# A change to a kernel

A Trainium2 kernel in raw Bass. Each change is traced through the code before it is run; then its result is given, and at the end why.

## The inputs

From the reference program:

~~~python
kernel_name = 'mk_xattn_ffn_d1_seqx_r8_256f14'
~~~

The reference program's inputs, by name, type and shape:

~~~text
x: float32 [8, 128, 256]
ctx_2048: float32 [8, 128, 256]
mask_BxS2_bk0: bool [8, 128]
L0_ffn_wa: float32 [256, 16]
L0_ffn_rg: float32 [16, 256, 128]
L0_ffn_rgb: float32 [16, 128]
L0_ffn_rw1: float32 [16, 256, 128]
L0_ffn_rb1: float32 [16, 128]
L0_ffn_rw2: float32 [16, 128, 256]
L0_ffn_rb2: float32 [16, 256]
L0_ffn_sg: float32 [2, 256, 128]
L0_ffn_sgb: float32 [2, 128]
L0_ffn_sw1: float32 [2, 256, 128]
L0_ffn_sb1: float32 [2, 128]
L0_ffn_sw2: float32 [2, 128, 256]
L0_ffn_sb2: float32 [2, 256]
~~~

## The kernel

This version passes the check below. Lines that stand in the diff are not repeated here, as marked.

~~~python
from contextlib import ExitStack
import concourse.bass as bass
from concourse import mybir
# ... lines 4 to 9 stand in the diff
EPS = 1e-5
NEG = -1e30
def xattn_moe(nc, x, ctx_mem, mask, wa, rg, rgb, rw1, rb1, rw2, rb2, sg, sgb, sw1, sb1, sw2, sb2, out):
    T, S, D = x.shape
    E, _, F = rg.shape
    SH = sg.shape[0]
    EA = E + SH
    KC = D // P
# ... lines 18 to 26 stand in the diff
        def sb(name, shape, dt=F32):
            return stack.enter_context(nc.sbuf_tensor(name, shape, dt))
        def sem(name):
            return stack.enter_context(nc.semaphore(name))
        bank = [stack.enter_context(nc.psum_tensor(f"bank{i}", [P, 512], F32)) for i in range(8)]
        ident = sb("ident", [P, P])
        power = sb("power", [P, T])
        ones_row = sb("ones_row", [1, P])
        expert_no = sb("expert_no", [P, T, E])
        xs = sb("xs", [P, T, D])
        mem = sb("mem", [P, T, D])
        mask_row = sb("mask_row", [1, T * P], U8)
        wa_sb = sb("wa_sb", [P, KC, E])
        bias_rows = sb("bias_rows", [2 * EA, F])
        b2_rows = sb("b2_rows", [EA, D])
        shut_row = sb("shut_row", [1, T * P])
        any_row = sb("any_row", [1, T])
        any_open = sb("any_open", [P, T])
        stats = sb("stats", [P, T, 6])
        mean_var = sb("mean_var", [P, T, 2])
        var_eps = sb("var_eps", [P, T])
        rstd = sb("rstd", [P, T])
        xn = sb("xn", [P, T, D])
        xm_t = sb("xm_t", [P, T, 4, P])
        row_max = sb("row_max", [P, T])
        neg_max = sb("neg_max", [P, T])
        probs = sb("probs", [P, T, P])
        prob_sum = sb("prob_sum", [P, T])
        prob_inv = sb("prob_inv", [P, T])
        prob_scale = sb("prob_scale", [P, T])
        probs_t = sb("probs_t", [P, T, P])
        acc = sb("acc", [P, T, D])
        stats2 = sb("stats2", [P, T, 6])
        mean_var2 = sb("mean_var2", [P, T, 2])
        var_eps2 = sb("var_eps2", [P, T])
        rstd2 = sb("rstd2", [P, T])
        hn = sb("hn", [P, T, D])
        hn_t = sb("hn_t", [P, KC, T * P])
        logits = sb("logits", [P, T, E])
        hit = sb("hit", [P, T, E])
        place = sb("place", [P, T, E])
        best = sb("best", [P, 2, T])
        best_no = sb("best_no", [P, 2, T])
        chosen = sb("chosen", [P, 2, T, E])
        rest = sb("rest", [P, T, E])
        exp_neg = sb("exp_neg", [P, 2, T])
        one_plus = sb("one_plus", [P, 2, T])
        gate_sum = sb("gate_sum", [P, T])
        gate_inv = sb("gate_inv", [P, T])
        share = sb("share", [P, 2, T])
        part = sb("part", [P, 2, T, E])
# ... lines 78 to 87 stand in the diff
        consts = sem("consts")
        power_made = sem("power_made")
        eps_made = sem("eps_made")
        eps2_made = sem("eps2_made")
        x_in = [sem("x_in0"), sem("x_in1")]
        mem_in = [sem("mem_in0"), sem("mem_in1")]
        mask_in = sem("mask_in")
        small_in = sem("small_in")
        w_in = [sem("w_in0"), sem("w_in1")]
        out_done = sem("out_done")
        shut_made = sem("shut_made")
        any_summed = sem("any_summed")
        any_made = sem("any_made")
        stat_made = sem("stat_made")
        aggr_made = sem("aggr_made")
        rstd_made = sem("rstd_made")
        xn_made = sem("xn_made")
        xm_turned = sem("xm_turned")
        xm_copied = sem("xm_copied")
        scores_made = sem("scores_made")
        max_made = sem("max_made")
        neg_made = sem("neg_made")
        probs_made = sem("probs_made")
        probs_turned = sem("probs_turned")
        probs_copied = sem("probs_copied")
        inv_made = sem("inv_made")
        scale_made = sem("scale_made")
        read_made = sem("read_made")
        h_made = sem("h_made")
        stat2_made = sem("stat2_made")
        aggr2_made = sem("aggr2_made")
        rstd2_made = sem("rstd2_made")
        hn_made = sem("hn_made")
        hn_turned = sem("hn_turned")
        hn_copied = sem("hn_copied")
        logits_made = sem("logits_made")
        route = sem("route")
        gate_exp = sem("gate_exp")
        combine_made = sem("combine_made")
        combine_turned = sem("combine_turned")
        combine_copied = sem("combine_copied")
        bias_turned = sem("bias_turned")
        bias_copied = sem("bias_copied")
# ... lines 131 to 137 stand in the diff
        y_made = sem("y_made")
        down_made = sem("down_made")
        down_added = sem("down_added")
        block = stack.enter_context(nc.Block())
        @block.sync
        def _(sp):
            for g, (a, b) in enumerate(((0, FIRST), (FIRST, T))):
                sp.dma_start(xs[:, a:b, :], x[a:b].rearrange("t p d -> p t d")).then_inc(x_in[g], 16)
                sp.dma_start(mem[:, a:b, :], ctx_mem[a:b].rearrange("t p d -> p t d")).then_inc(mem_in[g], 16)
                if g == 0:
                    sp.dma_start(mask_row[:, :], mask.rearrange("(o t) m -> o (t m)", o=1)).then_inc(mask_in, 16)
            sp.dma_start(wa_sb[:, :, :], wa.rearrange("(c p) e -> p c e", p=P)).then_inc(small_in, 16)
            for row, src in ((0, rgb), (E, sgb), (EA, rb1), (EA + E, sb1)):
                sp.dma_start(bias_rows[row:row + src.shape[0], :], src).then_inc(small_in, 16)
            sp.dma_start(b2_rows[0:E, :], rb2).then_inc(small_in, 16)
            sp.dma_start(b2_rows[E:EA, :], sb2).then_inc(small_in, 16)
            def load_expert(j, g, w1, w2):
                sp.dma_start(wg[:, j, :, :], g.rearrange("o (c p) f -> p (o c) f", p=P)).then_inc(w_in[j], 16)
                sp.dma_start(wu[:, j, :, :], w1.rearrange("o (c p) f -> p (o c) f", p=P)).then_inc(w_in[j], 16)
# ... lines 157 to 172 stand in the diff
                               pattern=[[-1, P]], channel_multiplier=1).then_inc(consts, 1)
            pool.memset(ones_row[:, :], 1.0).then_inc(consts, 1)
# ... lines 175 to 180 stand in the diff
                pool.wait_ge(mv_sem, b)
                pool.tensor_scalar(ve[:, a:b], mv[:, a:b, 1], EPS, None, ALU.add).then_inc(ve_sem, 1)
                pool.wait_ge(ve_sem, 1 if a == 0 else 2)
                pool.tensor_tensor(rs[:, a:b], ve[:, a:b], power[:, a:b], ALU.pow).then_inc(rs_sem, 1)
            for a, b in ((0, FIRST), (FIRST, T)):
                inverse_deviation(mean_var, var_eps, rstd, aggr_made, eps_made, rstd_made, a, b)
            inverse_deviation(mean_var2, var_eps2, rstd2, aggr2_made, eps2_made, rstd2_made, 0, T)
# ... lines 188 to 196 stand in the diff
                if t == 0:
                    pe.wait_ge(mem_in[0], 16)
                if t == FIRST:
                    pe.wait_ge(mem_in[1], 16)
                if t >= 2:
                    pe.wait_ge(xm_copied, t - 1)
                for c in range(KC):
                    pe.transpose(bank[t % 2][:, (KC + c) * P:(KC + c + 1) * P], mem[:, t, c * P:(c + 1) * P],
                                 ident[:, :])
                pe.wait_ge(xn_made, t + 1)
                for c in range(KC):
                    mm = pe.transpose(bank[t % 2][:, c * P:(c + 1) * P], xn[:, t, c * P:(c + 1) * P], ident[:, :])
                mm.then_inc(xm_turned, 1)
            for t in range(T):
                pe.wait_ge(xm_copied, t + 1)
                if t >= 2:
                    pe.wait_ge(probs_made, t - 1)
                for c in range(KC):
                    pe.matmul(bank[2 + t % 2][:, 0:P], xm_t[:, t, c, :], xm_t[:, t, KC + c, :],
                              start=(c == 0), stop=False)
                pe.matmul(bank[2 + t % 2][:, 0:P], ones_row[:, :], shut_row[:, t * P:(t + 1) * P],
                          start=False, stop=True).then_inc(scores_made, 1)
            for t in range(T):
                pe.wait_ge(probs_made, t + 1)
                if t >= 2:
                    pe.wait_ge(probs_copied, t - 1)
                pe.transpose(bank[4 + t % 2][:, 0:P], probs[:, t, :], ident[:, :]).then_inc(probs_turned, 1)
            pe.wait_ge(any_made, 1)
            for t in range(T):
                pe.wait_ge(probs_copied, t + 1)
                if t >= 2:
                    pe.wait_ge(h_made, t - 1)
                pe.matmul(bank[6 + t % 2][:, 0:D], probs_t[:, t, :], mem[:, t, :],
                          start=True, stop=True).then_inc(read_made, 1)
            pe.wait_ge(small_in, 7 * 16)
            pe.transpose(bank[4][:, 0:2 * EA], bias_rows[:, :], ident[0:2 * EA, 0:2 * EA]).then_inc(bias_turned, 1)
            for t in range(T):
                pe.wait_ge(hn_made, t + 1)
                if t >= 2:
                    pe.wait_ge(hn_copied, t - 1)
                for c in range(KC):
                    mm = pe.transpose(bank[t % 2][:, c * P:(c + 1) * P], hn[:, t, c * P:(c + 1) * P], ident[:, :])
                mm.then_inc(hn_turned, 1)
# ... lines 240 to 293 stand in the diff
        @block.scalar
        def _(act):
            def copy_inputs(t, j):
                act.wait_ge(xm_turned, t + 1)
                act.copy(xm_t[:, t, :, :], bank[j][:, :]).then_inc(xm_copied, 1)
            each_tile(copy_inputs)
            def exp_scores(t, j):
                act.wait_ge(neg_made, t + 1)
                act.activation(probs[:, t, :], bank[2 + j][:, 0:P], ACT.Exp,
                               bias=neg_max[:, t:t + 1], scale=SCALE,
                               accum_out=prob_sum[:, t:t + 1]).then_inc(probs_made, 1)
            each_tile(exp_scores)
            def copy_probs(t, j):
                act.wait_ge(probs_turned, t + 1)
                act.copy(probs_t[:, t, :], bank[4 + j][:, 0:P]).then_inc(probs_copied, 1)
            each_tile(copy_probs)
            act.wait_ge(bias_turned, 1)
            act.copy(bias_t[:, :], bank[4][:, 0:2 * EA]).then_inc(bias_copied, 1)
            def copy_hn(t, j):
                act.wait_ge(hn_turned, t + 1)
                act.copy(hn_t[:, :, t * P:(t + 1) * P],
                         bank[j][:, 0:D].rearrange("p (c s) -> p c s", c=KC)).then_inc(hn_copied, 1)
            each_tile(copy_hn)
            act.wait_ge(route, ROUTE_BEST)
            act.activation(exp_neg[:, :, :], best[:, :, :], ACT.Exp, scale=-1.0).then_inc(gate_exp, 1)
# ... lines 319 to 340 stand in the diff
            dve.tensor_scalar(shut_row[:, :], mask_row[:, :], -NEG / SCALE, NEG / SCALE,
                              ALU.mult, ALU.add).then_inc(shut_made, 1)
            dve.tensor_reduce(any_row[:, :], mask_row[:, :].rearrange("o (t m) -> o t m", t=T), AX.X,
                              ALU.max).then_inc(shut_made, 1)
            def layernorm(src, st, mv, rs, dst, st_sem, mv_sem, rs_sem, dst_sem, a, b, before=None):
                def moments(t, j):
                    if before is not None:
                        before(t, j)
                    dve.bn_stats(st[:, t, :], src[:, t, :]).then_inc(st_sem, 1)
                    dve.wait_ge(st_sem, t + 1)
                    dve.bn_aggr(mv[:, t, :], st[:, t, :]).then_inc(mv_sem, 1)
                each_tile(moments, a, b)
                dve.wait_ge(rs_sem, 1 if a == 0 else 2)
                def normalise(t, j):
                    dve.tensor_scalar(dst[:, t, :], src[:, t, :],
                                      mv[:, t, 0:1], rs[:, t:t + 1],
                                      ALU.subtract, ALU.mult).then_inc(dst_sem, 1)
                each_tile(normalise, a, b)
            for g, (a, b) in enumerate(((0, FIRST), (FIRST, T))):
                dve.wait_ge(x_in[g], 16)
                layernorm(xs, stats, mean_var, rstd, xn, stat_made, aggr_made, rstd_made, xn_made, a, b)
            dve.wait_ge(any_summed, 1)
            dve.tensor_copy(any_open[:, :], bank[7][:, 0:T]).then_inc(any_made, 1)
            def maxima(t, j):
                dve.wait_ge(scores_made, t + 1)
                dve.tensor_reduce(row_max[:, t:t + 1], bank[2 + j][:, 0:P], AX.X, ALU.max).then_inc(max_made, 1)
                dve.wait_ge(max_made, t + 1)
                dve.tensor_scalar(neg_max[:, t:t + 1], row_max[:, t:t + 1], -SCALE, None,
                                  ALU.mult).then_inc(neg_made, 1)
            each_tile(maxima)
            dve.wait_ge(probs_made, T)
            dve.reciprocal(prob_inv[:, :], prob_sum[:, :]).then_inc(inv_made, 1)
            dve.wait_ge(inv_made, 1)
            dve.wait_ge(any_made, 1)
            dve.tensor_tensor(prob_scale[:, :], prob_inv[:, :], any_open[:, :], ALU.mult).then_inc(scale_made, 1)
            dve.wait_ge(scale_made, 1)
            def add_readout(t, j):
                dve.wait_ge(read_made, t + 1)
                dve.scalar_tensor_tensor(out=acc[:, t, :], in0=bank[6 + j][:, 0:D],
                                         scalar=prob_scale[:, t:t + 1], in1=xs[:, t, :],
                                         op0=ALU.mult, op1=ALU.add).then_inc(h_made, 1)
                dve.wait_ge(h_made, t + 1)
            layernorm(acc, stats2, mean_var2, rstd2, hn, stat2_made, aggr2_made, rstd2_made, hn_made, 0, T,
                      before=add_readout)
            step = [0]
            def routed(ins):
                step[0] += 1
# ... lines 388 to 396 stand in the diff
                routed(dve.tensor_reduce(best[:, k, :], src[:, :, :], AX.X, ALU.max))
                dve.wait_ge(route, step[0])
                routed(dve.tensor_tensor(hit[:, :, :], src[:, :, :], over_experts(best[:, k, :]), ALU.is_lt))
                dve.wait_ge(route, step[0])
                routed(dve.scalar_tensor_tensor(out=place[:, :, :], in0=hit[:, :, :], scalar=float(E),
                                                in1=expert_no[:, :, :], op0=ALU.mult, op1=ALU.add))
                dve.wait_ge(route, step[0])
                routed(dve.tensor_reduce(best_no[:, k, :], place[:, :, :], AX.X, ALU.min))
                dve.wait_ge(route, step[0])
                routed(dve.tensor_tensor(chosen[:, k, :, :], expert_no[:, :, :], over_experts(best_no[:, k, :]),
                                         ALU.is_equal))
                dve.wait_ge(route, step[0])
                if k == 0:
                    routed(dve.scalar_tensor_tensor(out=rest[:, :, :], in0=chosen[:, 0, :, :], scalar=-3e38,
# ... lines 411 to 416 stand in the diff
            routed(dve.reciprocal(exp_neg[:, :, :], one_plus[:, :, :]))
            dve.wait_ge(route, step[0])
            routed(dve.tensor_tensor(gate_sum[:, :], exp_neg[:, 0, :], exp_neg[:, 1, :], ALU.add))
            dve.wait_ge(route, step[0])
            routed(dve.reciprocal(gate_inv[:, :], gate_sum[:, :]))
            dve.wait_ge(route, step[0])
            for k in range(2):
                routed(dve.tensor_tensor(share[:, k, :], exp_neg[:, k, :], gate_inv[:, :], ALU.mult))
            dve.wait_ge(route, step[0])
            for k in range(2):
                routed(dve.tensor_tensor(part[:, k, :, :], chosen[:, k, :, :], over_experts(share[:, k, :]),
                                         ALU.mult))
            dve.wait_ge(route, step[0])
            dve.tensor_tensor(combine[:, :, 0:E], part[:, 0, :, :], part[:, 1, :, :],
# ... lines 431 to 465 stand in the diff
_OUTS = [((8, 128, 256), "float32")]
def kernel(**inputs):
    import numpy as _np
    import concourse.bacc as _bacc
    from concourse import mybir as _mybir
    from concourse.bass_utils import run_bass_kernel_spmd as _run
    nc = _bacc.Bacc("TRN2", target_bir_lowering=False, num_devices=1)
    arrays, args = {}, []
    for name in _INS:
        a = _np.ascontiguousarray(inputs[name])
        arrays[f"in_{name}_dram"] = a
        args.append(nc.dram_tensor(f"in_{name}_dram", a.shape, _mybir.dt.from_np(a.dtype), kind="ExternalInput").ap())
    for i, (shape, dtype) in enumerate(_OUTS):
        dt = _mybir.dt.from_np(_np.dtype(dtype))
        args.append(nc.dram_tensor(f"out_{i}_dram", shape, dt, kind="ExternalOutput").ap())
    xattn_moe(nc, *args)
    r = _run(nc, [arrays], core_ids=[0])
    got = tuple(r.results[0][f"out_{i}_dram"] for i in range(len(_OUTS)))
    return got[0]
~~~

## The check

Each version is built for the chip and then run in the instruction-level simulator with its race detector on. The run must end, and the outputs must be finite and agree with the reference within bounds. A version can fail by a data race, a semaphore race, a deadlock, NaN or inf, wrong values, a read of memory that it has not written, or a refusal by the build. The simulator fills memory that was never written with NaN and refuses most reads of bytes that still belong to an earlier tile.

## Change 1, to the kernel above

~~~diff
--- before.py
+++ after.py
@@ -4,6 +4,9 @@
 P = 128
 F32 = mybir.dt.float32
 U8 = mybir.dt.uint8
+I32 = mybir.dt.int32
+U32 = mybir.dt.uint32
+BF16 = mybir.dt.bfloat16
 ALU = mybir.AluOpType
 ACT = mybir.ActivationFunctionType
 AX = mybir.AxisListType
@@ -18,9 +21,17 @@
     HALF = T * P // 2
     SCALE = float(D) ** -0.5
     FIRST = 2
+    K = 2
+    SLOT_READ = 5
+    CONSTS = 10
+    ROUTED_LOADS = 5 * E // 4 + 2
     ROUTE_BEST = 12
-    def col_of(e):
-        return E + e if isinstance(e, int) else e - SH
+    NT = K * T + E - 1
+    RING = 4
+    LAST_LAG = 3
+    PEELED = 7
+    TURNS = (NT - PEELED) // RING
+    assert NT == PEELED + RING * TURNS
     assert S == P and F == P and D == 2 * P and SH == 2 and E % 2 == 0
     stack = ExitStack()
     with stack:
@@ -78,10 +89,41 @@
         combine = sb("combine", [P, T, EA])
         combine_t = sb("combine_t", [EA, T * P])
         bias_t = sb("bias_t", [P, 2 * EA])
-        bias_now = sb("bias_now", [P, 2])
-        wg = sb("wg", [P, 2, KC, F])
-        wu = sb("wu", [P, 2, KC, F])
-        wd = sb("wd", [P, 2, D])
+        wg = sb("wg", [P, SH, KC, F])
+        wu = sb("wu", [P, SH, KC, F])
+        wd = sb("wd", [P, SH, D])
+        before = sb("before", [P, P])
+        ones = sb("ones", [P, P])
+        fill_mark = sb("fill_mark", [P, E, T])
+        lower = sb("lower", [P, E, E])
+        tile_no = sb("tile_no", [1, NT, E])
+        taken = sb("taken", [P, T, E])
+        fills = sb("fills", [P, E, T])
+        tiles = sb("tiles", [P, E])
+        tiles_before = sb("tiles_before", [P, E, E])
+        base = sb("base", [P, E])
+        end = sb("end", [1, E])
+        past = sb("past", [1, NT, E])
+        tile_expert_f = sb("tile_expert_f", [1, NT])
+        tile_expert = sb("tile_expert", [1, NT], I32)
+        slot_of = sb("slot_of", [P, T, E])
+        slot_part = sb("slot_part", [P, K, T, E])
+        slot_f = sb("slot_f", [P, K, T])
+        slot = sb("slot", [P, K, T], U32)
+        zeros = sb("zeros", [P, D])
+        w_gu = sb("w_gu", [P, KC, E, 2 * F])
+        w_d = sb("w_d", [P, E, D])
+        bias_gu = sb("bias_gu", [P, E, 2 * F])
+        slots_in = sb("slots_in", [P, RING, D])
+        slots_t = sb("slots_t", [P, 2, KC, P])
+        biased = sb("biased", [P, 2, 2 * F])
+        r_gated = sb("r_gated", [P, 2, F])
+        r_y = sb("r_y", [P, 2, F])
+        r_yt = sb("r_yt", [P, 2, P])
+        r_out = sb("r_out", [P, RING, D])
+        picked = xm_t[:, :, :, :].rearrange("p t (k c) s -> p k t (c s)", k=K)
+        slots_dram = nc.dram_tensor("slots_dram", [NT * P, D], F32).ap()
+        expert_out_dram = nc.dram_tensor("expert_out_dram", [NT * P, D], F32).ap()
         gated = sb("gated", [P, 2, HALF])
         y_t = sb("y_t", [P, 2, HALF])
         ident_made = sem("ident_made")
@@ -131,7 +173,29 @@
         hn_added = sem("hn_added")
         b2_made = sem("b2_made")
         b2_added = sem("b2_added")
-        bias_picked = sem("bias_picked")
+        zeros_made = sem("zeros_made")
+        slots_cleared = sem("slots_cleared")
+        routed_in = sem("routed_in")
+        taken_made = sem("taken_made")
+        ranks_made = sem("ranks_made")
+        slot_step = sem("slot_step")
+        slot_made = sem("slot_made")
+        tile_expert_made = sem("tile_expert_made")
+        slots_sent = sem("slots_sent")
+        slots_read = [sem(f"slots_read{j}") for j in range(RING)]
+        slots_turned = sem("slots_turned")
+        slots_copied = sem("slots_copied")
+        r_up_made = sem("r_up_made")
+        r_biased = sem("r_biased")
+        r_gelu_made = sem("r_gelu_made")
+        r_y_made = sem("r_y_made")
+        r_y_turned = sem("r_y_turned")
+        r_y_copied = sem("r_y_copied")
+        r_down_made = sem("r_down_made")
+        r_out_copied = sem("r_out_copied")
+        r_out_sent = [sem(f"r_out_sent{j}") for j in range(RING)]
+        picked_in = [sem(f"picked_in{i}") for i in range(K * T)]
+        picked_added = sem("picked_added")
         gate_made = sem("gate_made")
         up_made = sem("up_made")
         gelu_made = sem("gelu_made")
@@ -157,16 +221,50 @@
                 sp.dma_start(wd[:, j, :], w2.rearrange("o f d -> f (o d)")).then_inc(w_in[j], 16)
             for j in range(SH):
                 load_expert(j, sg[j:j + 1], sw1[j:j + 1], sw2[j:j + 1])
-            with sp.Fori(0, E // 2) as n:
-                for j in range(2):
-                    sp.wait_ge(down_made, 8 * n + 4 * (j + 1))
-                    e = bass.ds(2 * n + j, 1)
-                    load_expert(j, rg[e], rw1[e], rw2[e])
-            sp.wait_ge(down_added, 8 * EA)
-            sp.dma_start(out.rearrange("t p d -> p t d"), acc[:, :, :]).then_inc(out_done, 16)
-            sp.wait_ge(out_done, 16)
+            sp.wait_ge(zeros_made, 1)
+            sp.dma_start(slots_dram.rearrange("(i p) d -> p i d", p=P),
+                         zeros[:, :].rearrange("p (o d) -> p o d", o=1).broadcast_to([P, NT, D])).then_inc(slots_cleared, 16)
+            for e in range(0, E, 4):
+                for c in range(KC):
+                    sp.dma_start(w_gu[:, c, e:e + 4, 0:F],
+                                 rg[e:e + 4, c * P:(c + 1) * P, :].rearrange("e p f -> p e f")).then_inc(routed_in, 16)
+                    sp.dma_start(w_gu[:, c, e:e + 4, F:2 * F],
+                                 rw1[e:e + 4, c * P:(c + 1) * P, :].rearrange("e p f -> p e f")).then_inc(routed_in, 16)
+                sp.dma_start(w_d[:, e:e + 4, :], rw2[e:e + 4].rearrange("e f d -> f e d")).then_inc(routed_in, 16)
+            for half, src in enumerate((rgb, rb1)):
+                sp.dma_start(bias_gu[:, :, half * F:(half + 1) * F],
+                             src.rearrange("(o e) f -> o e f", o=1).broadcast_to([P, E, F])).then_inc(routed_in, 16)
+            def read_slots(n, c):
+                t = RING * n + c
+                sp.dma_start(slots_in[:, c % RING, :],
+                             slots_dram[bass.ds(t * P, P), :]).then_inc(slots_read[c % RING], 16)
+            def send_out(n, c):
+                t = RING * n + c
+                sp.wait_ge(r_out_copied, t + 1)
+                sp.dma_start(expert_out_dram[bass.ds(t * P, P), :],
+                             r_out[:, c % RING, :]).then_inc(r_out_sent[c % RING], 16)
+            def step(n, c):
+                sp.wait_ge(slots_turned, RING * n + c + 1)
+                read_slots(n, c + RING)
+                send_out(n, c - LAST_LAG)
+            sp.wait_ge(slots_sent, 16 * K * T)
+            for c in range(RING):
+                read_slots(0, c)
+            for c in range(LAST_LAG):
+                sp.wait_ge(slots_turned, c + 1)
+                read_slots(0, c + RING)
+            with sp.Fori(0, (NT - PEELED) // RING) as n:
+                for c in range(LAST_LAG, LAST_LAG + RING):
+                    step(n, c)
+            for c in range(NT - PEELED, NT):
+                send_out(0, c)
+            for t in range(T):
+                sp.wait_ge(picked_added, K * (t + 1))
+                sp.dma_start(out[t], acc[:, t, :]).then_inc(out_done, 16)
+            sp.wait_ge(out_done, 16 * T)
         @block.gpsimd
         def _(pool):
+            pool.memset(zeros[:, :], 0.0).then_inc(zeros_made, 1)
             pool.memset(ident[:, :], 0.0).then_inc(ident_made, 1)
             pool.wait_ge(ident_made, 1)
             pool.affine_select(out=ident[:, :], in_=ident[:, :], compare_op=ALU.not_equal, fill=1.0, base=0,
@@ -175,6 +273,18 @@
             pool.iota(expert_no[:, :, :], pattern=[[0, T], [1, E]], base=0, channel_multiplier=0,
                       allow_small_or_imprecise_dtypes=True).then_inc(consts, 1)
             pool.memset(combine[:, :, E:EA], 1.0).then_inc(consts, 1)
+            pool.memset(ones[:, :], 1.0).then_inc(consts, 1)
+            pool.wait_ge(consts, 5)
+            pool.affine_select(out=before[:, :], in_=ones[:, :], compare_op=ALU.is_gt, fill=0.0, base=0,
+                               pattern=[[1, P]], channel_multiplier=-1).then_inc(consts, 1)
+            pool.iota(fill_mark[:, :, :], pattern=[[0, E], [P, T]], base=0, channel_multiplier=0,
+                      allow_small_or_imprecise_dtypes=True).then_inc(consts, 1)
+            pool.memset(lower[:, :, :], 1.0).then_inc(consts, 1)
+            pool.iota(tile_no[:, :, :], pattern=[[1, NT], [0, E]], base=0, channel_multiplier=0,
+                      allow_small_or_imprecise_dtypes=True).then_inc(consts, 1)
+            pool.wait_ge(consts, 9)
+            pool.affine_select(out=lower[:, :, :], in_=lower[:, :, :], compare_op=ALU.is_gt, fill=0.0, base=0,
+                               pattern=[[1, E], [-1, E]], channel_multiplier=0).then_inc(consts, 1)
             pool.memset(power[:, :], -0.5).then_inc(power_made, 1)
             pool.wait_ge(power_made, 1)
             def inverse_deviation(mv, ve, rs, mv_sem, ve_sem, rs_sem, a, b):
@@ -188,9 +298,24 @@
             for t in range(T):
                 pool.wait_ge(hn_made, t + 1)
                 pool.tensor_tensor(acc[:, t, :], acc[:, t, :], hn[:, t, :], ALU.add).then_inc(hn_added, 1)
+            pool.wait_ge(slots_cleared, 16)
+            pool.wait_ge(slot_made, 1)
+            for t in range(T):
+                for k in range(K):
+                    pool.indirect_dma_start(
+                        out=slots_dram[:, :], out_offset=bass.IndirectOffsetOnAxis(ap=slot[:, k, t:t + 1], axis=0),
+                        in_=hn[:, t, :], in_offset=None).then_inc(slots_sent, 16)
+            for j in range(RING):
+                pool.wait_ge(r_out_sent[j], 16 * len(range(j, NT, RING)))
+            for t in range(T):
+                for k in range(K):
+                    pool.indirect_dma_start(
+                        out=picked[:, k, t, :], out_offset=None, in_=expert_out_dram[:, :],
+                        in_offset=bass.IndirectOffsetOnAxis(ap=slot[:, k, t:t + 1], axis=0)
+                    ).then_inc(picked_in[K * t + k], 16)
         @block.tensor
         def _(pe):
-            pe.wait_ge(consts, 4)
+            pe.wait_ge(consts, CONSTS)
             pe.wait_ge(shut_made, 2)
             pe.matmul(bank[7][:, 0:T], ones_row[:, :], any_row[:, :], start=True, stop=True).then_inc(any_summed, 1)
             for t in range(T):
@@ -240,54 +365,129 @@
             for t in range(T):
                 pe.wait_ge(hn_copied, t + 1)
                 for c in range(KC):
-                    mm = pe.matmul(bank[2][:, t * E:(t + 1) * E], hn_t[:, c, t * P:(t + 1) * P], wa_sb[:, c, :],
+                    mm = pe.matmul(bank[6][:, t * E:(t + 1) * E], hn_t[:, c, t * P:(t + 1) * P], wa_sb[:, c, :],
                                    start=(c == 0), stop=(c == KC - 1))
             mm.then_inc(logits_made, 1)
-            pe.wait_ge(combine_made, 2)
-            pe.wait_ge(bias_copied, 1)
-            for t in range(T):
-                mm = pe.transpose(bank[4 + t // 4][0:EA, (t % 4) * P:(t % 4 + 1) * P], combine[:, t, :], ident[:, :])
-            mm.then_inc(combine_turned, 1)
-            pe.wait_ge(combine_copied, 2)
-            for t in range(T):
-                if t >= 4:
-                    pe.wait_ge(b2_added, t - 3)
-                pe.matmul(bank[4 + t % 4][:, 0:D], combine_t[:, t * P:(t + 1) * P], b2_rows[:, :],
-                          start=True, stop=True).then_inc(b2_made, 1)
-            def expert(n, j, first):
-                e = 2 * n + j
-                pe.wait_ge(w_in[j], 48 * (n + 1))
-                for h in range(2):
-                    if not first:
-                        pe.wait_ge(gelu_made, 2 * (e - 1) + h + 1)
-                    for c in range(KC):
-                        mm = pe.matmul(bank[h][:, :], wg[:, j, c, :], hn_t[:, c, h * HALF:(h + 1) * HALF],
-                                       start=(c == 0), stop=(c == KC - 1))
-                    mm.then_inc(gate_made, 1)
-                    if not first:
-                        pe.wait_ge(y_made, 2 * (e - 1) + h + 1)
-                    for c in range(KC):
-                        mm = pe.matmul(bank[2 + h][:, :], wu[:, j, c, :], hn_t[:, c, h * HALF:(h + 1) * HALF],
-                                       start=(c == 0), stop=(c == KC - 1))
-                    mm.then_inc(up_made, 1)
+            def combine_biases():
+                pe.wait_ge(combine_made, 2)
+                for t in range(T):
+                    mm = pe.transpose(bank[4 + t // 4][0:EA, (t % 4) * P:(t % 4 + 1) * P], combine[:, t, :],
+                                      ident[:, :])
+                mm.then_inc(combine_turned, 1)
+                pe.wait_ge(combine_copied, 2)
+                for t in range(T):
+                    if t >= 4:
+                        pe.wait_ge(b2_added, t - 3)
+                    pe.matmul(bank[4 + t % 4][:, 0:D], combine_t[:, t * P:(t + 1) * P], b2_rows[:, :],
+                              start=True, stop=True).then_inc(b2_made, 1)
+            def ranks():
+                pe.wait_ge(taken_made, 1)
+                pe.matmul(bank[7][:, 0:T * E], before[:, :], taken[:, :, :], start=True, stop=False,
+                          skip_group_check=True)
+                for t in range(T):
+                    mm = pe.matmul(bank[7][:, (t + 1) * E:(T + 1) * E], ones[:, :],
+                                   taken[:, t:t + 1, :].broadcast_to([P, T - t, E]),
+                                   start=False, stop=(t == T - 1), skip_group_check=True)
+                mm.then_inc(ranks_made, 1)
+            def shared_up(e, h):
+                if e:
+                    pe.wait_ge(gelu_made, 2 * (e - 1) + h + 1)
+                for c in range(KC):
+                    mm = pe.matmul(bank[h][:, :], wg[:, e, c, :], hn_t[:, c, h * HALF:(h + 1) * HALF],
+                                   start=(c == 0), stop=(c == KC - 1))
+                mm.then_inc(gate_made, 1)
+                if e:
+                    pe.wait_ge(y_made, 2 * (e - 1) + h + 1)
+                for c in range(KC):
+                    mm = pe.matmul(bank[2 + h][:, :], wu[:, e, c, :], hn_t[:, c, h * HALF:(h + 1) * HALF],
+                                   start=(c == 0), stop=(c == KC - 1))
+                mm.then_inc(up_made, 1)
+            def shared_down(e):
                 for t in range(T):
                     q, r = t // (T // 2), t % (T // 2)
                     if r == 0:
                         pe.wait_ge(y_made, 2 * e + q + 1)
                     if t % 2 == 0:
-                        if first:
+                        if e == 0:
                             pe.wait_ge(b2_added, T)
                         else:
                             pe.wait_ge(down_added, 8 * (e - 1) + t + 2)
                     mm = pe.matmul(bank[4 + t // 2][:, (t % 2) * D:(t % 2 + 1) * D],
-                                   y_t[:, q, r * P:(r + 1) * P], wd[:, j, :], start=True, stop=True)
+                                   y_t[:, q, r * P:(r + 1) * P], wd[:, e, :], start=True, stop=True)
                     if t % 2:
                         mm.then_inc(down_made, 1)
-            for j in range(SH):
-                expert(0, j, j == 0)
-            with pe.Fori(1, EA // 2) as n:
-                for j in range(2):
-                    expert(n, j, False)
+            pe.wait_ge(w_in[0], 48)
+            shared_up(0, 0)
+            ranks()
+            shared_up(0, 1)
+            pe.wait_ge(bias_copied, 1)
+            pe.wait_ge(slot_step, SLOT_READ)
+            combine_biases()
+            shared_down(0)
+            pe.wait_ge(w_in[1], 48)
+            shared_up(1, 0)
+            shared_up(1, 1)
+            shared_down(1)
+            def turn_slots(n, c):
+                t = RING * n + c
+                pe.wait_ge(slots_read[c % RING], 16 * (n + c // RING + 1))
+                if isinstance(t, int) and t < 2:
+                    pe.wait_ge(gelu_made, 2 * SH)
+                else:
+                    pe.wait_ge(slots_copied, t - 1)
+                for k in range(KC):
+                    mm = pe.transpose(bank[c % 2][:, k * P:(k + 1) * P], slots_in[:, c % RING, k * P:(k + 1) * P],
+                                      ident[:, :])
+                mm.then_inc(slots_turned, 1)
+            def routed_up(n, c, e):
+                t = RING * n + c
+                pe.wait_ge(slots_copied, t + 1)
+                if isinstance(t, int) and t < 2:
+                    pe.wait_ge(y_made, 2 * SH)
+                else:
+                    pe.wait_ge(r_biased, t - 1)
+                for k in range(KC):
+                    mm = pe.matmul(bank[2 + c % 2][:, 0:2 * F], slots_t[:, c % 2, k, :],
+                                   w_gu[:, k, bass.ds(e, 1), :], start=(k == 0), stop=(k == KC - 1))
+                mm.then_inc(r_up_made, 1)
+            def routed_down(n, c, e):
+                t = RING * n + c
+                pe.wait_ge(r_y_copied, t + 1)
+                if isinstance(t, int) and t < 2:
+                    pe.wait_ge(down_added, T * SH)
+                else:
+                    pe.wait_ge(r_out_copied, t - 1)
+                pe.matmul(bank[6 + c % 2][:, 0:D], r_yt[:, c % 2, :], w_d[:, bass.ds(e, 1), :],
+                          start=True, stop=True).then_inc(r_down_made, 1)
+            def turn_y(n, c):
+                t = RING * n + c
+                pe.wait_ge(r_y_made, t + 1)
+                if isinstance(t, int) and t < 2:
+                    pe.wait_ge(down_added, T * SH)
+                else:
+                    pe.wait_ge(r_y_copied, t - 1)
+                pe.transpose(bank[4 + c % 2][:, 0:P], r_y[:, c % 2, :], ident[:, :]).then_inc(r_y_turned, 1)
+            def expert_of(n, c):
+                return pe.value_load(tile_expert[0:1, bass.ds(RING * n + c, 1)], min_val=0, max_val=E - 1)
+            def step(n, c):
+                s = c if isinstance(n, int) else None
+                if s is None or s < NT:
+                    turn_slots(n, c)
+                if s is None or 1 <= s < NT + 1:
+                    routed_up(n, c - 1, expert_of(n, c - 1))
+                if s is None or s >= LAST_LAG:
+                    routed_down(n, c - LAST_LAG, expert_of(n, c - LAST_LAG))
+                if s is None or 2 <= s < NT + 2:
+                    turn_y(n, c - 2)
+            pe.wait_ge(tile_expert_made, 1)
+            pe.wait_ge(routed_in, 16 * ROUTED_LOADS)
+            for c in range(PEELED):
+                step(0, c)
+            with pe.Fori(0, TURNS) as n:
+                for c in range(PEELED, PEELED + RING):
+                    step(n, c)
+            for c in range(NT, NT + LAST_LAG):
+                step(0, c)
         def each_tile(step, first=0, last=T):
             for t in range(first, last):
                 step(t, t % 2)
@@ -319,22 +519,46 @@
             act.wait_ge(combine_turned, 1)
             for q in range(2):
                 act.copy(combine_t[:, q * HALF:(q + 1) * HALF], bank[4 + q][0:EA, :]).then_inc(combine_copied, 1)
-            def expert(n, j, first):
-                e = 2 * n + j
-                act.wait_ge(gelu_made, 2 * e)
-                act.copy(bias_now[:, j:j + 1], bias_t[:, bass.ds(col_of(e), 1)]).then_inc(bias_picked, 1)
+            for e in range(SH):
                 for h in range(2):
-                    act.wait_ge(bias_picked, e + 1)
                     act.wait_ge(gate_made, 2 * e + h + 1)
-                    if not first:
+                    if e:
                         act.wait_ge(y_made, 2 * (e - 1) + h + 1)
                     act.activation(gated[:, h, :], bank[h][:, :], ACT.Gelu,
-                                   bias=bias_now[:, j:j + 1]).then_inc(gelu_made, 1)
-            for j in range(SH):
-                expert(0, j, j == 0)
-            with act.Fori(1, EA // 2) as n:
-                for j in range(2):
-                    expert(n, j, False)
+                                   bias=bias_t[:, E + e:E + e + 1]).then_inc(gelu_made, 1)
+            def copy_slots(n, c):
+                t = RING * n + c
+                act.wait_ge(slots_turned, t + 1)
+                if not isinstance(t, int) or t >= 2:
+                    act.wait_ge(r_up_made, t - 1)
+                act.copy(slots_t[:, c % 2, :, :], bank[c % 2][:, 0:D]).then_inc(slots_copied, 1)
+            def routed_gelu(n, c):
+                t = RING * n + c
+                act.wait_ge(r_biased, t + 1)
+                if not isinstance(t, int) or t >= 2:
+                    act.wait_ge(r_y_made, t - 1)
+                act.activation(r_gated[:, c % 2, :], biased[:, c % 2, 0:F], ACT.Gelu).then_inc(r_gelu_made, 1)
+            def copy_out(n, c):
+                t = RING * n + c
+                act.wait_ge(r_down_made, t + 1)
+                if not isinstance(t, int) or t >= RING:
+                    act.wait_ge(r_out_sent[c % RING], 16 * (n + c // RING))
+                act.copy(r_out[:, c % RING, :], bank[6 + c % 2][:, 0:D]).then_inc(r_out_copied, 1)
+            def step(n, c):
+                s = c if isinstance(n, int) else None
+                if s is None or s < NT:
+                    copy_slots(n, c)
+                if s is None or 1 <= s < NT + 1:
+                    routed_gelu(n, c - 1)
+                if s is None or s >= LAST_LAG:
+                    copy_out(n, c - LAST_LAG)
+            for c in range(PEELED):
+                step(0, c)
+            with act.Fori(0, TURNS) as n:
+                for c in range(PEELED, PEELED + RING):
+                    step(n, c)
+            for c in range(NT, NT + LAST_LAG):
+                step(0, c)
         @block.vector
         def _(dve):
             dve.wait_ge(mask_in, 16)
@@ -388,9 +612,9 @@
                 ins.then_inc(route, 1)
             def over_experts(v):
                 return v.rearrange("p (t o) -> p t o", o=1).broadcast_to([P, T, E])
-            dve.wait_ge(consts, 4)
+            dve.wait_ge(consts, CONSTS)
             dve.wait_ge(logits_made, 1)
-            routed(dve.tensor_copy(logits[:, :, :], bank[2][:, 0:T * E]))
+            routed(dve.tensor_copy(logits[:, :, :], bank[6][:, 0:T * E]))
             dve.wait_ge(route, 1)
             for k in range(2):
                 src = logits if k == 0 else rest
@@ -411,6 +635,8 @@
                                                     in1=logits[:, :, :], op0=ALU.mult, op1=ALU.add))
                     dve.wait_ge(route, step[0])
             assert step[0] == ROUTE_BEST
+            dve.wait_ge(consts, CONSTS)
+            dve.tensor_tensor(taken[:, :, :], chosen[:, 0, :, :], chosen[:, 1, :, :], ALU.add).then_inc(taken_made, 1)
             dve.wait_ge(gate_exp, 1)
             routed(dve.tensor_scalar(one_plus[:, :, :], exp_neg[:, :, :], 1.0, None, ALU.add))
             dve.wait_ge(route, step[0])
@@ -431,35 +657,103 @@
                               ALU.add).then_inc(combine_made, 1)
             dve.wait_ge(combine_made, 1)
             dve.sem_inc(combine_made, 1)
+            done = [0]
+            def slotted(ins):
+                done[0] += 1
+                ins.then_inc(slot_step, 1)
+                dve.wait_ge(slot_step, done[0])
+            dve.wait_ge(ranks_made, 1)
+            counts = bank[7][:, T * E:(T + 1) * E]
+            slotted(dve.tensor_tensor(fills[:, :, :], counts.rearrange("p (e o) -> p e o", o=1).broadcast_to([P, E, T]),
+                                      fill_mark[:, :, :], ALU.is_gt))
+            slotted(dve.tensor_reduce(tiles[:, :], fills[:, :, :], AX.X, ALU.add))
+            slotted(dve.tensor_tensor(tiles_before[:, :, :], lower[:, :, :],
+                                      tiles[:, :].rearrange("p (o f) -> p o f", o=1).broadcast_to([P, E, E]), ALU.mult))
+            slotted(dve.tensor_reduce(base[:, :], tiles_before[:, :, :], AX.X, ALU.add))
+            slotted(dve.scalar_tensor_tensor(out=slot_of[:, :, :],
+                                             in0=base[:, :].rearrange("p (o e) -> p o e", o=1).broadcast_to([P, T, E]),
+                                             scalar=float(P), in1=bank[7][:, 0:T * E].rearrange("p (t e) -> p t e", t=T),
+                                             op0=ALU.mult, op1=ALU.add))
+            assert done[0] == SLOT_READ
+            for k in range(K):
+                slotted(dve.tensor_tensor(slot_part[:, k, :, :], chosen[:, k, :, :], slot_of[:, :, :], ALU.mult))
+            slotted(dve.tensor_reduce(slot_f[:, :, :], slot_part[:, :, :, :], AX.X, ALU.add))
+            dve.tensor_copy(slot[:, :, :], slot_f[:, :, :]).then_inc(slot_made, 1)
+            slotted(dve.tensor_tensor(end[:, :], base[0:1, :], tiles[0:1, :], ALU.add))
+            slotted(dve.tensor_tensor(past[:, :, :], end[:, :].rearrange("p (o e) -> p o e", o=1).broadcast_to([1, NT, E]),
+                                      tile_no[:, :, :], ALU.is_le))
+            slotted(dve.tensor_reduce(tile_expert_f[:, :], past[:, :, :], AX.X, ALU.add))
+            dve.tensor_scalar(tile_expert[:, :], tile_expert_f[:, :], float(E - 1), None,
+                              ALU.min).then_inc(tile_expert_made, 1)
             for t in range(T):
                 dve.wait_ge(b2_made, t + 1)
                 dve.wait_ge(hn_added, t + 1)
                 dve.tensor_tensor(acc[:, t, :], bank[4 + t % 4][:, 0:D], acc[:, t, :], ALU.add).then_inc(b2_added, 1)
-            def expert(n, j, first):
-                e = 2 * n + j
+            for e in range(SH):
                 for h in range(2):
                     dve.wait_ge(up_made, 2 * e + h + 1)
                     dve.wait_ge(gelu_made, 2 * e + h + 1)
-                    if not first:
+                    if e:
                         dve.wait_ge(down_made, 4 * (e - 1) + 2 * h + 2)
                     dve.scalar_tensor_tensor(out=y_t[:, h, :], in0=bank[2 + h][:, :],
-                                             scalar=bias_t[:, bass.ds(EA + col_of(e), 1)], in1=gated[:, h, :],
+                                             scalar=bias_t[:, EA + E + e:EA + E + e + 1], in1=gated[:, h, :],
                                              op0=ALU.add, op1=ALU.mult).then_inc(y_made, 1)
                 for t in range(T):
                     if t % 2 == 0:
                         dve.wait_ge(down_made, 4 * e + t // 2 + 1)
-                    if first:
+                    if e == 0:
                         dve.wait_ge(b2_added, t + 1)
                     else:
                         dve.wait_ge(down_added, 8 * (e - 1) + t + 1)
-                    dve.scalar_tensor_tensor(out=acc[:, t, :], in0=bank[4 + t // 2][:, (t % 2) * D:(t % 2 + 1) * D],
-                                             scalar=combine[:, t, bass.ds(col_of(e), 1)], in1=acc[:, t, :],
-                                             op0=ALU.mult, op1=ALU.add).then_inc(down_added, 1)
-            for j in range(SH):
-                expert(0, j, j == 0)
-            with dve.Fori(1, EA // 2) as n:
-                for j in range(2):
-                    expert(n, j, False)
+                    dve.tensor_tensor(acc[:, t, :], bank[4 + t // 2][:, (t % 2) * D:(t % 2 + 1) * D], acc[:, t, :],
+                                      ALU.add).then_inc(down_added, 1)
+            def add_bias(n, c, e):
+                t = RING * n + c
+                dve.wait_ge(r_up_made, t + 1)
+                if not isinstance(t, int) or t >= 2:
+                    dve.wait_ge(r_y_made, t - 1)
+                dve.tensor_tensor(biased[:, c % 2, :], bank[2 + c % 2][:, 0:2 * F],
+                                  bias_gu[:, bass.ds(e, 1), :].rearrange("p o f -> p (o f)"), ALU.add).then_inc(r_biased, 1)
+            def multiply(n, c):
+                t = RING * n + c
+                dve.wait_ge(r_biased, t + 1)
+                dve.wait_ge(r_gelu_made, t + 1)
+                if not isinstance(t, int) or t >= 2:
+                    dve.wait_ge(r_y_turned, t - 1)
+                dve.tensor_tensor(r_y[:, c % 2, :], r_gated[:, c % 2, :], biased[:, c % 2, F:2 * F],
+                                  ALU.mult).then_inc(r_y_made, 1)
+            def copy_y(n, c):
+                t = RING * n + c
+                dve.wait_ge(r_y_turned, t + 1)
+                if not isinstance(t, int) or t >= 2:
+                    dve.wait_ge(r_down_made, t - 1)
+                dve.tensor_copy(r_yt[:, c % 2, :], bank[4 + c % 2][:, 0:P]).then_inc(r_y_copied, 1)
+            def step(n, c):
+                s = c if isinstance(n, int) else None
+                if s is None or 1 <= s < NT + 1:
+                    e = dve.value_load(tile_expert[0:1, bass.ds(RING * n + c - 1, 1)], min_val=0, max_val=E - 1)
+                    add_bias(n, c - 1, e)
+                    multiply(n, c - 1)
+                if s is None or 2 <= s < NT + 2:
+                    copy_y(n, c - 2)
+            dve.wait_ge(tile_expert_made, 1)
+            dve.wait_ge(routed_in, 16 * ROUTED_LOADS)
+            for c in range(PEELED):
+                step(0, c)
+            with dve.Fori(0, TURNS) as n:
+                for c in range(PEELED, PEELED + RING):
+                    step(n, c)
+            for c in range(NT, NT + LAST_LAG):
+                step(0, c)
+            for t in range(T):
+                for k in range(K):
+                    dve.wait_ge(picked_in[K * t + k], 16)
+                    if k == 0:
+                        dve.wait_ge(down_added, T * (SH - 1) + t + 1)
+                    else:
+                        dve.wait_ge(picked_added, K * t + k)
+                    dve.scalar_tensor_tensor(out=acc[:, t, :], in0=picked[:, k, t, :], scalar=share[:, k, t:t + 1],
+                                             in1=acc[:, t, :], op0=ALU.mult, op1=ALU.add).then_inc(picked_added, 1)
 _INS = ["x", "ctx_2048", "mask_BxS2_bk0", "L0_ffn_wa", "L0_ffn_rg", "L0_ffn_rgb", "L0_ffn_rw1", "L0_ffn_rb1",
         "L0_ffn_rw2", "L0_ffn_rb2", "L0_ffn_sg", "L0_ffn_sgb", "L0_ffn_sw1", "L0_ffn_sb1", "L0_ffn_sw2",
         "L0_ffn_sb2"]
~~~

### Trace

1. Hunks in order.
- Constants: K=2, SLOT_READ=5, CONSTS=10, NT=K·T+E−1, RING=4, LAST_LAG=3, PEELED=7. `col_of` goes.
- Buffers: `wg/wu/wd` take SH rows; routing, slot and resident-weight buffers are new; `picked` is a view of `xm_t`; two DRAM scratch tensors.
- Semaphores: `bias_picked` leaves; slot, ring and pick semaphores arrive.
- SP: zero-fill of `slots_dram`, resident weights, ring reads, ring sends, per-tile output.
- Pool: `zeros`, `ones`, `before`, `fill_mark`, `lower`, `tile_no`; scatters and gathers.
- PE: logits move from bank 2 to bank 6; ranks in bank 7; shared experts; pipelined routed tiles.
- ACT and DVE: matching stages, slot arithmetic, final weighted adds.

2. Sizes. The output gives T=8, D=256. The shapes give E=16: NT=16+15=31, TURNS=(31−7)/4=6, 7+24=31, so the assertion holds. Loads: e=0,4,8,12 give 4·(2·2+1)=20, plus 2 biases, equal to `ROUTED_LOADS = 5 * E // 4 + 2` = 22. SBUF: the large new buffers are `w_gu` 32 KiB, `w_d` 16, `bias_gu` 16, rings 8; with the smaller ones and the older roughly 100 KiB the total is near 195 KiB, under the limit.

3. Does `consts` reach 10, each value made before use? ident 1, ones_row 2, expert_no 3, combine 4, ones 5; `pool.wait_ge(consts, 5)`; before 6, fill_mark 7, lower 8, tile_no 9; `pool.wait_ge(consts, 9)`; lower 10. The in-place select therefore follows its memset. PE and DVE wait for 10.

4. Rank mathematics. `before` keeps 1 where i−p>0, so with lhsT=`before` row i gets the sum over p<i, an exclusive rank. The first matmul has start=True on columns 0:128. For t=0 the ones-matmul writes columns 16:144 with start=False. Are columns 128:144 uninitialised? The Trainium skill's PSUM page says that the first matmul's flag clears written bits over the whole bank; thus 128:144 is overwritten at t=0 and added to for t=1..7. Tile t gets the sums of tiles below t; 128:144 gets total counts on all partitions. Order on PE is program order.

5. Slot arithmetic. `fill_mark`=128t, so `tiles`=ceil(count/128). `lower` keeps f<e, so `base` is the sum of preceding tiles; slot=128·base+rank, an exact integer in fp32. Total assignments are 2048, so the ceilings sum to at most 16+15=31: no slot exceeds row 3967. `tile_expert` counts ends at or below the tile and clamps to 15. Each dependent step goes through `slotted`, which waits. `slot_part` reduces over E to [P,K,T]. The PSUM operand count per instruction is one.

6. `step` in the DVE block starts as a list used by `routed`, then is redefined by `def step(n, c)`. Is `routed` called later? The last printed call precedes; the later code uses `slotted` with `done`. `before` is also a parameter of `layernorm`, local there. Both close.

7. Bank reuse. Logits in bank 6: `pe.wait_ge(hn_copied, t + 1)` follows `hn_made`, which follows every `h_made` (all moments precede normalise), so readouts from banks 6 and 7 are over. Ranks in bank 7 follow `taken_made`. `combine_biases` writes bank 7 at t=3: `pe.wait_ge(slot_step, SLOT_READ)` covers the fifth step, the last reader of bank 7. Bank 6 logits were copied before that. Bank 4's bias copy is covered by `pe.wait_ge(bias_copied, 1)`, which also reaches ACT through `combine_turned` before `bias=bias_t[...]`.

8. Does PE's early ordering hang? PE does gate/up h=0, ranks, h=1, then waits for slot_step 5. DVE needs `gate_exp` (ACT, after route 12) and `ranks_made`; neither needs later PE work. ACT stands at `combine_turned`, given once PE passes slot_step and `combine_made` 2. DVE then reaches the b2 adds. Each is met.

9. Shared tail. `down_added` totals 16. For e=1, t=0, PE waits 8·0+0+2=2, both readers of bank 4. `gate_made` for e=1 waits `gelu_made` h+1. The plain add matches the shared weight 1.0 set in `combine[:, :, E:EA]`.

10. Ring, first trips. SP reads 0..3 after `slots_sent` 256 (16 scatters). After slots_turned 1,2,3 it reads 4,5,6. Loop n=0, c=3: waits turned 4, reads 7, sends 0. n=5, c=6: waits 27, reads 30, sends 23. Tail sends 24..30: all 31. PE waits for t=7 (n=0,c=7): 16·(0+1+1)=32, the second load of slot 3; for t=22 (n=3,c=10): 16·(3+2+1)=96, the sixth. A reload waits for the turn that consumed its predecessor, so one DMA per ring semaphore is in flight. The DMA page's warning against two DMAs filling one intermediate count does not apply.

11. Output ring. `copy_out` t=4 waits r_out_sent[0]≥16; t=7 in the loop (n=0,c=7) waits 16; t=22 in the loop (n=4,c=6) waits 80, five sends of slot 2. A send of t+4 follows that copy, so again one is in flight. Pool waits 8,8,8,7 sends times 16, matching 31.

12. Pipeline, step c. PE: turn c, up c−1, down c−3, transpose y of c−2. ACT: copy c, gelu c−1, copy_out c−3. DVE: bias and multiply c−1, copy_y c−2.
PE at c=3: turn 3 needs slots_copied 2 (ACT steps 0,1); up 2 needs slots_copied 3 and r_biased 1; down 0 needs r_y_copied 1, from DVE step 2, fed by PE's transpose in step 2; transpose y1 needs r_y_made 2 from DVE step 2. No wait looks forward.
Epilogue c=31: up 30, down 28, y 29; c=32: down 29, y 30; c=33: down 30. ACT copies 28..30.
PE's turn c needs SP's read, queued before send c−7; that send only needs copy_out from an earlier step. No cycle is found.

13. Overwrites. `slots_t` waits up t−2; `biased` waits r_y_made, whose multiply waited for gelu; `r_gated` waits r_y_made; `r_y` waits r_y_turned; `r_yt` waits r_down_made; banks 0/1, 2/3, 4/5 and 6/7 wait slots_copied, r_biased, r_y_copied, r_out_copied. Tiles 0 and 1 instead wait gelu_made 4, y_made 4, down_added 16.

14. DRAM. `zeros_made` precedes the clear; `slots_cleared` precedes scatters; `slots_sent` total precedes reads. Could the sixteen unordered scatters collide? Every out operand is `slots_dram[:, :]`, but ranks make each (token,k) row distinct, so the bytes are disjoint. Whether the detector judges rows or the whole operand is not visible; this remains a residual risk. Padding rows were zeroed, so they stay finite.

15. Gathers. `picked` over `xm_t`: k·2+c splits the four blocks, contiguous 256 elements per (t,k). The score matmuls that read `xm_t` precede r_out_sent by chain. Each gather has its own semaphore. DVE adds with down_added 8+t+1, then picked_added 2t+1; SP sends tile t at picked_added 2(t+1). b2 enters once, through `combine`, so `share` multiplies only the bare expert output.

16. Dynamic operands. `value_load` on PE and DVE follows `tile_expert_made`; slices `bass.ds(e, 1)` lie in 0..15. Moving operands of 256 fp32 fit one bank. Nothing shown forbids these.

17. Forecast: no fault is found. The riskiest access is the scatter into `slots_dram` followed by ring reads, closed by `sp.wait_ge(slots_sent, 16 * K * T)`; the remaining doubt is conservative race detection or a builder rule on the new operands. A pass is expected.

Verdict before the run: it passes the check (chance of passing: 80 in 100).

### Result

The version passed the check.

## Why change 1 passed

A near version failed with a data race:

~~~text
PsumBankConflict: PSUM bank conflict (core 0): DVE READ(bank2) and the earlier PE WRITE(bank2) both use PSUM bank 2, partitions 0-31, and nothing orders them: the earlier instruction is PE instruction #110 and engine DVE is only synchronized with PE instructions through #106.
Prior Instruction I-576 :  PE Matmult out=[dt.float32@bank2_set:[[512, 128], [1, 512]]] in=[dt.float32@hn_t_set+1024:[[2048, 128], [1, 512]], dt.float32@wu_set+128:[[512, 128], [1, 128]]] start_tensor_calc=False stop_tensor_calc=True tile_size=(128, 128) tile_position=(0, 0)  update:S[up_made]++1
[cut]
~~~

From that version to this one:

~~~diff
--- before.py
+++ after.py
@@ -366,5 +366,5 @@
                 pe.wait_ge(hn_copied, t + 1)
                 for c in range(KC):
-                    mm = pe.matmul(bank[2][:, t * E:(t + 1) * E], hn_t[:, c, t * P:(t + 1) * P], wa_sb[:, c, :],
+                    mm = pe.matmul(bank[6][:, t * E:(t + 1) * E], hn_t[:, c, t * P:(t + 1) * P], wa_sb[:, c, :],
                                    start=(c == 0), stop=(c == KC - 1))
             mm.then_inc(logits_made, 1)
@@ -615,5 +615,5 @@
             dve.wait_ge(consts, CONSTS)
             dve.wait_ge(logits_made, 1)
-            routed(dve.tensor_copy(logits[:, :, :], bank[2][:, 0:T * E]))
+            routed(dve.tensor_copy(logits[:, :, :], bank[6][:, 0:T * E]))
             dve.wait_ge(route, 1)
             for k in range(2):
~~~

The easiest break is the logits bank. The change moves `shared_up(0, 0)` ahead of `combine_biases()`. Its up matmuls write `bank[2 + h]`, bank 2 for h=0, and with e=0 they wait for no DVE read. In the kernel before the change, `pe.wait_ge(combine_made, 2)` stood before every expert, so DVE's logits copy out of bank 2 was long over.

The near version kept the logits in bank 2. The message names PE #110, a write of `bank2` from `wu_set+128` that updates `up_made`: the second up matmul of `shared_up(0, 0)`. The DVE read is cut from the message; it is likely `dve.tensor_copy(logits[:, :, :], bank[2][:, 0:T * E])`, since the other DVE reads of that bank afterwards wait for `up_made` or, in `add_bias`, for `r_up_made`. The synchronisation through #106 fits `logits_made`, with two gate and two up matmuls after it.

The passing version uses `bank[6]`, which the shared gate and up matmuls (banks 0 to 3) and the ranks (bank 7) never touch. PE next writes bank 6 in `combine_biases()`, after `pe.wait_ge(slot_step, SLOT_READ)`, which follows the copy in DVE's own chain. The rule is in the message and in the PSUM page of the Trainium skill: two engines on one bank and quadrant must be ordered.

On a chip. No chip run of this version is shown, and a pass in the simulator leaves that open.

The trace in hindsight. The forecast was right. Step 7 decided it: it followed bank 6 from the readouts to "Bank 6 logits were copied before that", which holds through `slot_step`. It did not ask what `shared_up(0, 0)` overwrites before `combine_biases()`, the place where the near version broke, so the reason for moving the logits stayed unseen. Recounted numbers hold: 31 tiles, row 3967, 22 loads, waits of 32, 96 and 80. Step 2 took E=16 from the shapes, a value that the assertion and the load count both fit. The result settles the doubts of steps 14 and 16: the checker accepted the sixteen scatters and the dynamic operands.

To carry over. When a change moves matmuls ahead of a wait on another engine, list each PSUM bank they write and check that its last reader is still ordered before them, or that the earlier data has moved to a bank they do not touch.
